# A change to a kernel

A Trainium2 kernel in Tile for eight cores. Each change is traced through the code before it is run; then its result is given, and at the end why.

## The inputs

From the reference program:

~~~python
kernel_name = 'mk_flamingo_gated_d1_seqx_r8_492b33'
~~~

The reference program's inputs, by name, type and shape, before any split over the cores:

~~~text
x: bfloat16 [16, 100, 128]
ctx_768: bfloat16 [16, 1444, 96]
g_xattn: bfloat16 [1]
g_ffn: bfloat16 [1]
L0_xattn_w_q: bfloat16 [128, 1024]
L0_xattn_w_k: bfloat16 [96, 1024]
L0_xattn_w_v: bfloat16 [96, 1024]
L0_xattn_w_o: bfloat16 [1024, 128]
L0_xattn_b_o: bfloat16 [128]
L0_ffn_norm1_w: bfloat16 [128]
L0_ffn_norm2_w: bfloat16 [128]
L0_ffn_wq: bfloat16 [128, 128]
L0_ffn_wk: bfloat16 [128, 128]
L0_ffn_wv: bfloat16 [128, 128]
L0_ffn_wo: bfloat16 [128, 128]
L0_ffn_router_w: bfloat16 [128, 8]
L0_ffn_sh_gate: bfloat16 [128, 256]
L0_ffn_sh_up: bfloat16 [128, 256]
L0_ffn_sh_down: bfloat16 [256, 128]
L0_ffn_e_gate: bfloat16 [8, 128, 256]
L0_ffn_e_up: bfloat16 [8, 128, 256]
L0_ffn_e_down: bfloat16 [8, 256, 128]
~~~

## The kernel

This version passes the check below. Parts that the changes do not touch are left out, as marked.

~~~python
import concourse.bass as bass
from concourse import mybir
AF = mybir.ActivationFunctionType
ALU = mybir.AluOpType
F32 = mybir.dt.float32
BF = mybir.dt.bfloat16
U32 = mybir.dt.uint32
I32 = mybir.dt.int32
NB, S, D = 2, 100, 128
KV, C = 1444, 96
NFULL = 11
KREM = KV - NFULL * 128
H, DH = 16, 64
NE, FF = 8, 256
PASSES = (((0, 768), (768, 1600)), ((0, 1152), (1152, 1600)))
RLO, RHI = 896, 704
PRIO = 600
UNIT = 1024
SCALE = float(DH) ** -0.5
SA_SCALE = 8.0 ** -0.5
SA_MAX = 50.0
SUM_LO, SUM_HI = 1e-30, 1e33
NCHK = 2 * (13 + H)
def input_shard_spec():
    m = ("core_a", "core_b", "hbm")
    return {"x": (m, None, None), "ctx_768": (m, None, None)}
def kernel(tc, ins, outs):
    nc = tc.nc
    out = outs[0]
    I = {k.replace("L0_", ""): v for k, v in ins.items()}
# ... lines 31 to 35 left out
    ):
        def W(shape, dt, name):
            return wp.tile(shape, dt, name=name)
        def T(shape, dt, name, bufs=2):
            return tp.tile(shape, dt, name=name, bufs=bufs)
        def bank2():
            return psp.tile([128, 2, 512], F32, name="sps", tag="S", bufs=2)
        def acc1():
            return psp.tile([128, 512], F32, name="accps", tag="A", bufs=2)
        def misc(dt=F32):
            return psp.tile([128, 512 if dt == F32 else 1024], dt, name="mps", tag="M", bufs=2)
        wz = W([128, 128], BF, "wz")
        nc.vector.memset(wz[:], 1.0)
        warm = W([128, 1], F32, "warm")
        nc.scalar.activation(warm[:], wz[:, 0:1], AF.Exp)
        def filler(ps, n, k=4):
            for _ in range(n):
                nc.tensor.matmul(ps[:, 0:128 * k], wz[:], wz[:].unsqueeze(1).broadcast_to([128, k, 128]), start=True,
                                 stop=True, skip_group_check=True)
# ... lines 55 to 67 left out
        ld = nc.sync.dma_start
        def load_ctx(b, c0, c1):
            ld(out=cx[b][:, c0:c1, :],
               in_=I["ctx_768"][b, 0:NFULL * 128, :].rearrange("(p c) d -> p c d", c=NFULL)[:, c0:c1, :])
        def load_rem(b):
            for o in (0, 64):
                ld(out=cr[b][o:o + KREM, :], in_=I["ctx_768"][b, NFULL * 128:KV, :])
# ... lines 75 to 111 left out
        VC, AC = nc.vector.tensor_copy, nc.scalar.copy
# ... lines 113 to 115 left out
        def lnstat(b):
            st = T([S, 6], F32, "stx")
            nc.vector.bn_stats(st[:], xs[:, b, :])
            nc.vector.bn_aggr(mvx[:, b, :], st[:])
            nc.vector.tensor_scalar(r0[:, b:b + 1], mvx[:, b, 1:2], 1e-5, None, ALU.add)
            nc.gpsimd.tensor_tensor(r0[:, b:b + 1], r0[:, b:b + 1], nhalf[0:S, 0:1], ALU.pow)
        def xpose(b):
            ps = misc(BF)
            xn = T([S, D], BF, "xn")
            nc.vector.tensor_scalar(xn[:], xs[:, b, :], mvx[:, b, 0:1], r0[:, b:b + 1], ALU.subtract, ALU.mult)
            nc.tensor.transpose(ps[:, 0:S], xn[:], ident[0:S, 0:S])
            VC(xT[:, b, :], ps[:, 0:S])
        wkT = W([128, 8, C], BF, "wkT")
        wvT = W([128, 8, C], BF, "wvT")
        def wT(src, t, j0, j1, eng):
            ps = misc(BF)
            for j in range(j0, j1):
                nc.tensor.transpose(ps[:, (j - j0) * C:(j - j0 + 1) * C], src[:, j * 128:(j + 1) * 128], ident[0:C, 0:C])
            eng(t[:, j0:j1, :].rearrange("p j c -> p (j c)"), ps[:, 0:(j1 - j0) * C])
        cT = [W([C, NFULL * 128 + 64], BF, f"cT{b}") for b in range(NB)]
        def ctxT(b, c0, c1, eng):
            ps = misc(BF)
            for c in range(c0, c1):
                nc.tensor.transpose(ps[0:C, (c - c0) * 128:(c - c0 + 1) * 128], cx[b][:, c, :], ident[:])
            n = (c1 - c0) * 128
            if c1 == NFULL:
                nc.tensor.transpose(ps[0:C, n:n + KREM], cr[b][0:KREM, :], ident[0:KREM, 0:KREM])
                nc.tensor.transpose(ps[0:C, n + KREM:n + 64], cr[b][0:64 - KREM, :], ident[0:64 - KREM, 0:64 - KREM])
                n += 64
            eng(cT[b][:, c0 * 128:c0 * 128 + n], ps[0:C, 0:n])
        qT = W([128, 8, NB, S], BF, "qT")
        qp = [W([C, H, S], BF, f"qp{b}") for b in range(NB)]
        def qstep(b, u, pss, engs):
            n = 4 // len(engs)
            for i, eng in enumerate(engs):
                for k in range(n):
                    j = u * 4 + i * n + k
                    nc.tensor.matmul(pss[i][:, k * S:(k + 1) * S], wq[:, j * 128:(j + 1) * 128], xT[:, b, :],
                                     start=(k == 0), stop=(k == n - 1), skip_group_check=True)
            for i, eng in enumerate(engs):
                j = u * 4 + i * n
                eng(qT[:, j:j + n, b, :], pss[i][:, 0:n * S].rearrange("p (j s) -> p j s", j=n))
        def qprime(b, u, pss, ea, eb):
            for k in range(4):
                for i in range(2):
                    j = u * 4 + k
                    nc.tensor.matmul(pss[i][0:C, k * S:(k + 1) * S], wkT[64 * i:64 * i + 64, j, :],
                                     qT[64 * i:64 * i + 64, j, b, :], start=(k == 0), stop=(k == 3),
                                     skip_group_check=True)
            dst = qp[b][:, u * 8:(u + 1) * 8, :].rearrange("p (k i) s -> p i k s", i=2)
            for i, eng in ((0, ea), (1, eb)):
                eng(dst[:, i], pss[i][0:C, 0:400].rearrange("p (k s) -> p k s", k=4))
# ... lines 168 to 187 left out
        v9 = [W([S, H, 9], BF, f"v9{b}") for b in range(NB)]
        def prep_ca(b):
            nc.gpsimd.memset(ca[b][:, :, 96:98], 1.0)
            nc.gpsimd.memset(car[b][:], 0.0)
            nc.gpsimd.tensor_copy(ca[b][:, 0:4, 0:C], cx[b][:, 0:4, :])
            nc.gpsimd.tensor_copy(ca[b][:, 4:NFULL, 0:C], cx[b][:, 4:NFULL, :])
            for k, o in enumerate((0, 64)):
                nc.gpsimd.memset(car[b][o:o + KREM, k, 96:97], 1.0)
                nc.gpsimd.tensor_copy(car[b][o:o + KREM, k, 0:C], cr[b][o:o + KREM, :])
        prep_ca(0)
        chk = W([128, NCHK], F32, "chk")
# ... lines 199 to 201 left out
        ones = W([128, 1], BF, "ones")
# ... lines 203 to 213 left out
        n12f = W([D, 2], F32, "n12f")
# ... lines 215 to 219 left out
        def gates():
            with tc.issue_after(main["exp"].ins):
                nc.scalar.activation(g[:], gb[:], AF.Tanh)
            bog = W([S, D], F32, "bog")
            nc.gpsimd.tensor_scalar(bog[:], bo[:], g[0:S, 0:1], 0.0, ALU.mult, ALU.add)
            for b in range(NB):
                nc.gpsimd.tensor_tensor(xb[:, b, :], bog[:], xs[:, b, :], ALU.add)
# ... lines 227 to 258 left out
        PR = [W([128, RLO], BF, f"PR{b}") for b in range(NB)]
        x1s = [W([S, D], F32, f"x1s{b}") for b in range(NB)]
        class Pass:
            def __init__(self, b, i):
                self.b, self.i = b, i
                self.q0, self.q1 = PASSES[b][i]
                self.nq = self.q1 - self.q0
                ntile = (self.nq + 127) // 128
                self.starts = [min(t * 128, self.nq - 128) for t in range(ntile)]
                self.P = self.acc = None
                self.done = 0
                total = NFULL * self.nq
                self.units = [(self, p, min(UNIT, total - p)) for p in range(0, total, UNIT)]
                if i == 0:
                    self.units.append((self, -1, RLO))
            def emit_s(self, pos, n):
                b, nq, q0 = self.b, self.nq, self.q0
                qf = qp[b][:].rearrange("p h s -> p (h s)")
                ps = bank2()
                if pos < 0:
                    for a in range(0, RLO, 512):
                        e = min(RLO, a + 512)
                        for o, q in ((0, 0), (64, RHI)):
                            nc.tensor.matmul(ps[o:o + 64, a // 512, 0:e - a], cT[b][:, NFULL * 128:NFULL * 128 + 64],
                                             qf[:, q + a:q + e], start=True, stop=True, skip_group_check=True)
                    return ps
                if self.P is None:
                    self.P = pp.tile([128, NFULL * 1152], BF, name="P", bufs=2)
                a = pos
                while a < pos + n:
                    c = a // nq
                    e = min((c + 1) * nq, pos + n, pos + ((a - pos) // 512 + 1) * 512)
                    o = a - pos
                    nc.tensor.matmul(ps[:, o // 512, o % 512:o % 512 + e - a], cT[b][:, c * 128:(c + 1) * 128],
                                     qf[:, q0 + a - c * nq:q0 + e - c * nq], start=True, stop=True,
                                     skip_group_check=True)
                    a = e
                return ps
            def emit_exp(self, ps, pos, n):
                dst = PR[self.b][:] if pos < 0 else self.P[:, pos:pos + n]
                return nc.scalar.activation(dst, ps[:].rearrange("p a b -> p (a b)")[:, 0:n], AF.Exp, scale=SCALE)
            def pv(self, c):
                first = self.acc is None
                if first:
                    self.acc = [acc1() for _ in range((len(self.starts) + 4) // 5)]
                    if self.i == 1 and c == 0:
                        self.pv_(NFULL, True, False)
                        first = False
                self.pv_(c, first, c == (NFULL if self.i == 0 else NFULL - 1))
            def pv_(self, c, first, last):
                b, nq = self.b, self.nq
                for t, s0 in enumerate(self.starts):
                    if c < NFULL:
                        lhs, rhs = self.P[:, c * nq + s0:c * nq + s0 + 128], ca[b][:, c, 0:97]
                    else:
                        q = self.q0 + s0
                        hi = q + 128 > RLO
                        lhs = PR[b][:, q - RHI:q - RHI + 128] if hi else PR[b][:, q:q + 128]
                        rhs = car[b][:, int(hi), 0:97]
                    nc.tensor.matmul(self.acc[t // 5][:, (t % 5) * 97:(t % 5) * 97 + 97], lhs, rhs,
                                     start=(first and t % 5 == 0), stop=last, skip_group_check=True)
            def pv_upto(self, pos):
                while self.done < NFULL and (self.done + 1) * self.nq <= pos:
                    self.pv(self.done)
                    self.done += 1
            def finish(self):
                self.pv_upto(NFULL * self.nq)
                if self.i == 0:
                    self.pv(NFULL)
                with tc.high_priority(offset=PRIO):
                    self.norm()
            def norm(self):
                c0 = self.b * 13 + (0 if self.i == 0 else 13 - len(self.starts))
                rc = chk[:, c0:c0 + len(self.starts)]
                ont = T([128, 10, C], BF, "ont")
                ntile = len(self.starts)
                for k in range((ntile + 4) // 5):
                    m = min(5, ntile - 5 * k)
                    av = self.acc[k][:, 0:485].rearrange("p (t c) -> p t c", c=97)[:, 0:m]
                    nc.vector.reciprocal(rc[:, 5 * k:5 * k + m], av[:, :, 96])
                    nc.vector.tensor_tensor(ont[:, 5 * k:5 * k + m, :], av[:, :, 0:C],
                                            rc[:, 5 * k:5 * k + m].unsqueeze(2).broadcast_to([128, m, C]), ALU.mult)
                self.ont = ont
            def outT(self, last=False):
                with tc.high_priority(offset=PRIO):
                    self.outT_(last)
            def outT_(self, last):
                b, ont, ntile = self.b, self.ont, len(self.starts)
                of = oT[b][:].rearrange("p h s -> p (h s)")
                for k in range((ntile + 4) // 5):
                    tps = misc(BF)
                    ts = self.starts[5 * k:5 * k + 5]
                    for t, s0 in enumerate(ts):
                        nc.tensor.transpose(tps[0:C, s0 - ts[0]:s0 - ts[0] + 128], ont[:, 5 * k + t, :], ident[:])
                    n = ts[-1] + 128 - ts[0]
                    o = self.q0 + ts[0]
                    if last:
                        m = n // 2
                        AC(of[:, o:o + m], tps[0:C, 0:m])
                        VC(of[:, o + m:o + n], tps[0:C, m:n])
                    else:
                        VC(of[:, o:o + n], tps[0:C, 0:n])
        def x1_steps(b, h0, h1, base, dst, step=16):
            ps = misc()
            for h in range(h0, h1):
                nc.tensor.matmul(ps[0:S, 0:D], oT[b][:, h, :], wvo[:, h, :], start=(h == h0), stop=(h == h1 - 1))
                if h % step == step - 1 and h < h1 - 1:
                    yield
            nc.vector.scalar_tensor_tensor(dst, ps[0:S, 0:D], g[0:S, 0:1], base, ALU.mult, ALU.add)
        def x1_part(*args):
            for _ in x1_steps(*args):
                pass
        res = [W([S, D], BF, f"res{b}") for b in range(NB)]
        x1 = [W([S, D], F32, f"x1_{b}") for b in range(NB)]
        X = [W([S, D], F32, f"X_{b}") for b in range(NB)]
        X2 = [W([S, D], F32, f"X2_{b}") for b in range(NB)]
        x1p = [W([S, D], F32, f"x1p_{b}") for b in range(NB)]
        h2T = [W([D, S], BF, f"h2T{b}") for b in range(NB)]
        def safe_scores(pA, qx, kT, k):
            r = 32 * k
            ps = misc()
            for j in range(4):
                nc.tensor.matmul(ps[0:S, j * S:(j + 1) * S], qx[r:r + 32, j, :], kT[r:r + 32, :], start=True, stop=True,
                                 tile_position=(r, 0), skip_group_check=True)
            sc = ps[0:S, 0:400].rearrange("p (j t) -> p j t", j=4)
            nm = T([S, 4], F32, "nm4")
            nc.vector.tensor_reduce(nm[:], sc, mybir.AxisListType.X, ALU.max)
            nc.vector.tensor_scalar(nm[:], nm[:], -SA_SCALE, None, ALU.mult)
            pS = T([S, 4, S], BF, "pS")
            for j in range(4):
                nc.scalar.activation(pS[:, j, :], sc[:, j, :], AF.Exp, scale=SA_SCALE, bias=nm[:, j:j + 1])
            ps = misc(BF)
            for j in range(4):
                nc.tensor.transpose(ps[0:S, j * S:(j + 1) * S], pS[:, j, :], ident[0:S, 0:S])
            VC(pA[:, 4 * k:4 * k + 4, :].rearrange("p j s -> p (j s)"), ps[0:S, 0:400])
        def safe_cross(b, h):
            ps, pt = bank2(), misc()
            for n in range(2):
                nc.tensor.matmul(ps[0:S, n, :], qp[b][:, h, :], cT[b][:, n * 512:(n + 1) * 512], start=True, stop=True,
                                 skip_group_check=True)
            nc.tensor.matmul(pt[0:S, 0:KV - 1024], qp[b][:, h, :], cT[b][:, 1024:KV], start=True, stop=True)
            sa, sb = ps[0:S].rearrange("p a b -> p (a b)"), pt[0:S, 0:KV - 1024]
            m2 = T([S, 2], F32, "m2")
            nc.vector.reduce_max(m2[:, 0:1], sa, axis=mybir.AxisListType.X)
            nc.vector.reduce_max(m2[:, 1:2], sb, axis=mybir.AxisListType.X)
            nm = T([S, 1], F32, "nm1")
            nc.vector.tensor_scalar(nm[:], m2[:, 0:1], m2[:, 1:2], -SCALE, ALU.max, ALU.mult)
            P = T([S, KV], BF, "Psafe", 1)
            nc.scalar.activation(P[:, 0:1024], sa, AF.Exp, scale=SCALE, bias=nm[:])
            nc.scalar.activation(P[:, 1024:KV], sb, AF.Exp, scale=SCALE, bias=nm[:])
            PT = T([128, NFULL + 1, S], BF, "PTsafe", 1)
            for c0, c1 in ((0, 6), (6, NFULL + 1)):
                ps = misc(BF)
                for c in range(c0, c1):
                    n = min(128, KV - c * 128)
                    nc.tensor.transpose(ps[0:n, (c - c0) * S:(c - c0 + 1) * S], P[:, c * 128:c * 128 + n], ident[0:S, 0:S])
                m = c1 - c0 - (c1 > NFULL)
                VC(PT[:, c0:c0 + m, :].rearrange("p c s -> p (c s)"), ps[:, 0:m * S])
                if c1 > NFULL:
                    VC(PT[0:KREM, NFULL, :], ps[0:KREM, m * S:(m + 1) * S])
            ps = misc()
            for c in range(NFULL):
                nc.tensor.matmul(ps[0:S, 0:97], PT[:, c, :], ca[b][:, c, 0:97], start=(c == 0), stop=False)
            nc.tensor.matmul(ps[0:S, 0:97], PT[0:KREM, NFULL, :], car[b][0:KREM, 0, 0:97], start=False, stop=True)
            rr = T([S, 1], F32, "rsafe")
            nc.vector.reciprocal(rr[:], ps[0:S, 96:97])
            o = T([S, C], BF, "osafe")
            nc.vector.tensor_scalar(o[:], ps[0:S, 0:C], rr[:], None, ALU.mult)
            ps = misc(BF)
            nc.tensor.transpose(ps[0:C, 0:S], o[:], ident[0:S, 0:S])
            VC(oT[b][:, h, :], ps[0:C, 0:S])
        def ffn_head(b, heads=(0, H), base=None, safe=False):
            yield from x1_steps(b, heads[0], heads[1], xb[:, b, :] if base is None else base, x1[b][:], 4)
            st = T([S, 6], F32, "stf")
            nc.vector.bn_stats(st[:], x1[b][:])
# ... lines 434 to 437 left out
            pw = nc.gpsimd.tensor_tensor(rr[:, 0:1], rr[:, 0:1], nhalf[0:S, 0:1], ALU.pow)
            nc.vector.tensor_scalar(rr[:, 1:2], mv[:, 1:2], 1e-5, None, ALU.add)
            with tc.issue_after(pw.ins):
                nc.gpsimd.tensor_tensor(rr[:, 1:2], rr[:, 1:2], nhalf[0:S, 0:1], ALU.pow)
# ... lines 442 to 448 left out
            hT = T([D, S], BF, "hT")
            nc.vector.tensor_scalar(hT[:], ps[:, 0:S], n12f[:, 0:1], None, ALU.mult)
            yield
            psq = misc()
            for j in range(4):
                nc.tensor.matmul(psq[:, j * S:(j + 1) * S], wqm[:, j, :], hT[:], start=True, stop=True, skip_group_check=True)
            ps = misc()
            nc.tensor.matmul(ps[:, 0:S], fw["wk"][:], hT[:], start=True, stop=True, skip_group_check=True)
            nc.tensor.matmul(ps[0:S, 128:256], hT[:], fw["wv"][:], start=True, stop=True, skip_group_check=True)
            qx = T([D, 4, S], BF, "qx")
            kT = T([D, S], BF, "kT")
            qf = qx[:].rearrange("p j s -> p (j s)")
            VC(qf, psq[:, 0:400])
            VC(kT[:], ps[:, 0:S])
            VC(v9[b][:, :, 0:8], ps[0:S, 128:256].rearrange("p (h e) -> p h e", h=H))
            yield
            yield
            yield
            yield
            pA = T([S, H, S], BF, "pA")
            def score(dst, k):
                r = 32 * k
                nc.tensor.matmul(dst, kT[r:r + 32, :], qx[r:r + 32].rearrange("p j s -> p (j s)"),
                                 start=True, stop=True, tile_position=(r, 0))
            def expo(k0, n, src):
                nc.scalar.activation(pA[:, k0 * 4:(k0 + n) * 4, :].rearrange("p (k j) s -> p k (j s)", k=n), src,
                                     AF.Exp, scale=SA_SCALE, bias=samax[0:S, :])
            if safe:
                for k in range(4):
                    safe_scores(pA, qx, kT, k)
            else:
                for k0 in (0, 2):
                    pss = [misc(), misc()]
# ... lines 482 to 489 left out
            for h in range(H):
                nc.tensor.matmul(ps[0:S, h * 9:(h + 1) * 9], pA[:, h, :], v9[b][:, h, :], start=(h == 0), stop=(h == H - 1),
                                 skip_group_check=True)
                if h % 4 == 3:
                    yield
            av = ps[0:S, 0:H * 9].rearrange("p (h e) -> p h e", e=9)
            rs = chk[0:S, 26 + b * H:26 + (b + 1) * H]
            nc.vector.reciprocal(rs, av[:, :, 8])
            cc = T([S, H, 8], BF, "cc")
# ... lines 499 to 503 left out
            ccT = T([D, S], BF, "ccT")
            VC(ccT[:], ps[:, 0:S])
            yield
            ps = misc()
# ... lines 508 to 510 left out
            ss = T([S, 1], F32, "ss")
            nc.vector.scalar_tensor_tensor(sq[:], X2[b][:], 1.0, X2[b][:], ALU.mult, ALU.mult, accum_out=ss[:])
            r2 = T([S, 1], F32, "r2")
            nc.vector.tensor_scalar(r2[:], ss[:], 1.0 / D, 1e-6, ALU.mult, ALU.add)
            pw = nc.gpsimd.tensor_tensor(r2[:], r2[:], nhalf[0:S, 0:1], ALU.pow)
            with tc.issue_after(pw.ins):
                nc.gpsimd.tensor_scalar(x1p[b][:], X2[b][:], g[0:S, 1:2], 0.0, ALU.mult, ALU.add)
# ... lines 518 to 520 left out
            h2 = T([S, D], BF, "h2")
            nc.vector.tensor_scalar(h2[:], X2[b][:], r2[:], None, ALU.mult)
            ps = misc(BF)
            nc.tensor.transpose(ps[:, 0:S], h2[:], ident[0:S, 0:S])
            nc.vector.tensor_scalar(h2T[b][:], ps[:, 0:S], n12f[:, 1:2], None, ALU.mult)
            yield
        def gate_up(b, ps, e):
            for w, o in ((eg, 0), (eu, 200)):
                for f in range(2):
                    nc.tensor.matmul(ps[:, o + f * S:o + (f + 1) * S], w[:, e, f * 128:(f + 1) * 128], h2T[b][:],
                                     start=True, stop=True, skip_group_check=True)
        class Router:
            def __init__(self, b, hw):
                self.hw = hw
                self.ps = misc()
                nc.tensor.matmul(self.ps[0:S, 0:NE], h2T[b][:], rw[:], start=True, stop=True)
            def top(self):
                lg = self.ps[0:S, 0:NE]
                self.m8 = T([S, 8], F32, "m8")
                nc.vector.max(self.m8[:], lg)
                self.dd = T([S, 8], F32, "dd")
                nc.vector.tensor_scalar(self.dd[:], self.m8[:], self.m8[:, 0:1], None, ALU.subtract)
            def index(self):
                ix = T([S, 8], U32, "ix")
                nc.vector.max_index(ix[:], self.m8[:], self.ps[0:S, 0:NE])
                ixf = T([S, 2], F32, "ixf")
                nc.gpsimd.tensor_copy(ixf[:], ix[:, 0:2])
                cw = T([S, 2, NE], F32, "cw")
                for k in range(2):
                    nc.gpsimd.tensor_scalar(cw[:, k, :], iota8[:], ixf[:, k:k + 1], self.hw, ALU.is_equal, ALU.mult)
                self.cs = T([S, 2, NE], F32, "cs")
                nc.gpsimd.tensor_tensor(self.cs[:, 0, :], cw[:, 1, :], cw[:, 0, :], ALU.add)
                nc.gpsimd.tensor_tensor(self.cs[:, 1, :], cw[:, 1, :], cw[:, 0, :], ALU.subtract)
            def exps(self, by_tanh):
                self.ee = T([S, 8], F32, "ee")
                self.se = T([S, 1], F32, "se")
                if by_tanh:
                    self.td = T([S, 8], F32, "td")
                    nc.scalar.activation(self.td[:], self.dd[:], AF.Tanh, scale=0.5)
                else:
                    nc.scalar.activation(self.ee[:], self.dd[:], AF.Exp, accum_out=self.se[:])
            def exps2(self):
                tr = T([S, 8], F32, "tr")
                nc.vector.tensor_scalar(tr[:], self.td[:], -1.0, 1.0, ALU.mult, ALU.add)
                nc.vector.reciprocal(tr[:], tr[:])
                nc.vector.scalar_tensor_tensor(self.ee[:], self.td[:], 1.0, tr[:], ALU.add, ALU.mult, accum_out=self.se[:])
            def gap(self):
                ri = T([S, 1], F32, "ri")
                nc.vector.reciprocal(ri[:], self.se[:])
                dl = T([S, 1], F32, "dl")
                nc.vector.tensor_scalar(dl[:], self.ee[:, 1:2], -1.0, ri[:], ALU.add, ALU.mult)
                self.wt = T([S, 1], F32, "wt")
                nc.scalar.activation(self.wt[:], dl[:], AF.Tanh, scale=0.5)
            def combine(self, cb):
                nc.vector.scalar_tensor_tensor(cb[:], self.cs[:, 1, :], self.wt[:], self.cs[:, 0, :], ALU.mult, ALU.add)
        class Moe:
            def __init__(self, b):
                self.b = b
                self.hid = W([128, NE + 1, 2, S], BF, f"hid{b}")
                self.ys = W([S, NE, D], BF, f"ys{b}")
                self.ps, self.sg = {}, {}
            def gu(self, e, n, alloc):
                t = alloc()
                self.ps[e] = t if n == 2 else t[:, 0:512].unsqueeze(1)
                for k in range(n):
                    gate_up(self.b, self.ps[e][:, k, :], e + k)
            def act(self, e, n, fn, **kw):
                self.sg[e] = T([128, n, 2 * S], BF, f"sg{n}", 4)
                nc.scalar.activation(self.sg[e][:], self.ps[e][:, 0:n, 0:200], fn, **kw)
            def hv(self, e, n):
                return self.hid[:, e:e + n].rearrange("p e f s -> p e (f s)")
            def mul_tanh(self, e, n):
                ga = T([128, n, 2 * S], BF, f"ga{n}", 2)
                nc.vector.scalar_tensor_tensor(ga[:], self.sg[e][:], 1.0, self.ps[e][:, 0:n, 0:200], ALU.add, ALU.mult)
                nc.vector.scalar_tensor_tensor(self.hv(e, n), ga[:], 0.5, self.ps[e][:, 0:n, 200:400], ALU.mult, ALU.mult)
            def mul(self, e, n):
                nc.vector.tensor_tensor(self.hv(e, n), self.sg[e][:], self.ps[e][:, 0:n, 200:400], ALU.mult)
            def down(self, e0, n):
                ps = misc()
                for k in range(n):
                    for f in range(2):
                        nc.tensor.matmul(ps[0:S, k * D:(k + 1) * D], self.hid[:, e0 + k, f, :], ed[:, e0 + k, f, :],
                                         start=(k == 0 and f == 0), stop=(k == n - 1 and f == 1), skip_group_check=True)
                return ps
            def scale_dve(self, e0, n, ps, cb):
                nc.vector.tensor_tensor(self.ys[:, e0:e0 + n, :], ps[0:S, 0:n * D].rearrange("p (e d) -> p e d", e=n),
                                        cb[:, e0:e0 + n].unsqueeze(2).broadcast_to([S, n, D]), ALU.mult)
            def scale_act(self, e0, n, ps, cb):
                for e in range(n):
                    nc.scalar.mul(self.ys[:, e0 + e, :], ps[0:S, e * D:(e + 1) * D], cb[:, e0 + e:e0 + e + 1])
            def total(self, last):
                b = self.b
                ps = acc1()
                def shared():
                    for f in range(2):
                        nc.tensor.matmul(ps[0:S, 0:D], self.hid[:, NE, f, :], ed[:, NE, f, :],
                                         start=(f == 0 and not last), stop=(f == 1 and last))
                if not last:
                    shared()
                for e in range(NE):
                    nc.tensor.matmul(ps[0:S, 0:D], ident[0:S, 0:S], self.ys[:, e, :], start=(last and e == 0),
                                     stop=(e == NE - 1 and not last))
                if last:
                    shared()
                nc.vector.scalar_tensor_tensor(res[b][:], ps[0:S, 0:D], g[0:S, 1:2], x1p[b][:], ALU.mult, ALU.add)
        cbs = {}
        def route(b):
            r = Router(b, 0.5)
            r.top()
            r.exps(False)
            r.index()
            r.gap()
            if b not in cbs:
                cbs[b] = W([S, NE], F32, f"cb{b}")
            r.combine(cbs[b])
        def check_sums():
            ok = T([128, NCHK], F32, "ok")
            nc.vector.tensor_scalar(ok[:], chk[:], 1.0 / SUM_HI, None, ALU.is_ge)
            ok2 = T([128, NCHK], F32, "ok2")
            cnt = T([128, 1], F32, "cnt")
            nc.vector.scalar_tensor_tensor(ok2[:], chk[:], 1.0 / SUM_LO, ok[:], ALU.is_le, ALU.mult, accum_out=cnt[:])
            cntb = T([128, 1], BF, "cntb")
            VC(cntb[:], cnt[:])
            ps = acc1()
            nc.tensor.matmul(ps[0:1, 0:1], cntb[:], ones[:], start=True, stop=True)
            bad = W([1, 1], I32, "bad")
            nc.vector.tensor_scalar(bad[:], ps[0:1, 0:1], float(128 * NCHK), None, ALU.not_equal)
            return bad
        def recompute(m0):
            for b in range(NB):
                for h in range(H):
                    safe_cross(b, h)
                for _ in ffn_head(b, safe=True):
                    pass
            route(0)
            for e in range(0, NE + 1, 2):
                n = 2 if e < NE else 1
                m0.gu(e, n, bank2 if n == 2 else misc)
                m0.act(e, n, AF.Silu)
                m0.mul(e, n)
            m0.scale_dve(0, 4, m0.down(0, 4), cbs[0])
            nc.scalar.activation(warm[0:S, :], m0.ys[:, 3, 0:1], AF.Silu)
        def tail():
            m0, m1 = Moe(0), Moe(1)
            with tc.manual_schedule():
                bad = tail_a(m0)
            PEe, ACTe, DVEe, POOLe = (mybir.EngineType.PE, mybir.EngineType.Activation, mybir.EngineType.DVE,
                                      mybir.EngineType.Pool)
            v = nc.values_load(bad[0:1, 0:1], engines=[PEe, ACTe, DVEe, POOLe], min_val=0, max_val=1)
            with tc.If(v > 0, preferred_fallthrough_block=False) as cmp:
                recompute(m0)
                tail_b(m0, m1)
            with cmp.Else():
                with tc.manual_schedule():
                    tail_b(m0, m1)
        def tail_a(m0):
            b = 1
            p = passes[3]
            fps = acc1()
            p.finish()
            filler(fps, 2)
            of = oT[b][:].rearrange("p h s -> p (h s)")
            ta, tb = misc(BF), misc(BF)
            for t, dst in ((0, ta[0:C, 0:128]), (1, ta[0:C, 128:256]), (2, tb[0:C, 0:128]), (3, tb[0:C, 64:192])):
                nc.tensor.transpose(dst, p.ont[:, t, :], ident[:])
            AC(of[:, p.q0:p.q0 + 256], ta[0:C, 0:256])
            VC(of[:, p.q0 + 256:p.q1], tb[0:C, 0:192])
            filler(fps, 2)
            x1_part(b, 11, H, x1s[1][:], x1[b][:])
            m0.gu(0, 2, bank2)
            m0.gu(2, 2, bank2)
            m0.act(0, 2, AF.Tanh, scale=0.5)
            m0.act(2, 2, AF.Tanh, scale=0.5)
            st = T([S, 6], F32, "stf")
            nc.vector.bn_stats(st[:], x1[b][:])
            mv = T([S, 2], F32, "mvf")
            nc.vector.bn_aggr(mv[:], st[:])
            rr = T([S, 2], F32, "rr")
            nc.vector.tensor_scalar(rr[:, 0:1], mv[:, 1:2], 1.0 + 1e-6, 1e-11, ALU.mult, ALU.add)
            nc.gpsimd.tensor_tensor(rr[:, 0:1], rr[:, 0:1], nhalf[0:S, 0:1], ALU.pow)
            nc.vector.tensor_scalar(rr[:, 1:2], mv[:, 1:2], 1e-5, None, ALU.add)
            nc.gpsimd.tensor_tensor(rr[:, 1:2], rr[:, 1:2], nhalf[0:S, 0:1], ALU.pow)
            filler(fps, 4)
            hh = T([S, D], BF, "hh")
            nc.vector.tensor_scalar(hh[:], x1[b][:], mv[:, 0:1], rr[:, 0:1], ALU.subtract, ALU.mult)
            ps = misc(BF)
            nc.tensor.transpose(ps[:, 0:S], hh[:], ident[0:S, 0:S])
            hT = T([D, S], BF, "hT")
            nc.vector.tensor_scalar(hT[:], ps[:, 0:S], n12f[:, 0:1], None, ALU.mult)
            filler(fps, 1)
            pq = [acc1(), misc()]
            for j in range(4):
                nc.tensor.matmul(pq[j // 2][:, (j % 2) * S:(j % 2 + 1) * S], wqm[:, j, :], hT[:], start=True, stop=True,
                                 skip_group_check=True)
            ps = misc()
            nc.tensor.matmul(ps[:, 0:S], fw["wk"][:], hT[:], start=True, stop=True, skip_group_check=True)
            nc.tensor.matmul(ps[0:S, 128:256], hT[:], fw["wv"][:], start=True, stop=True, skip_group_check=True)
            qx = T([D, 4, S], BF, "qx")
            kT = T([D, S], BF, "kT")
            AC(qx[:, 0:2].rearrange("p j s -> p (j s)"), pq[0][:, 0:200])
            VC(qx[:, 2:4].rearrange("p j s -> p (j s)"), pq[1][:, 0:200])
            AC(kT[:], ps[:, 0:S])
            VC(v9[b][:, :, 0:8], ps[0:S, 128:256].rearrange("p (h e) -> p h e", h=H))
            filler(fps, 1)
            pA = T([S, H, S], BF, "pA")
            pss = [acc1(), acc1(), misc(), misc()]
            for k in range(4):
                r = 32 * k
                nc.tensor.matmul(pss[k][0:S, 0:400], kT[r:r + 32, :], qx[r:r + 32].rearrange("p j s -> p (j s)"),
                                 start=True, stop=True, tile_position=(r, 0))
            for k in range(4):
                nc.scalar.activation(pA[:, k * 4:k * 4 + 4, :].rearrange("p j s -> p (j s)"), pss[k][0:S, 0:400],
                                     AF.Exp, scale=SA_SCALE, bias=samax[0:S, :])
            if k == 3:
                m0.gu(4, 2, bank2)
            nc.scalar.activation(warm[0:S, :], pA[:, H - 1, S - 1:S], AF.Silu)
            nc.vector.tensor_scalar(X[b][:], x1[b][:], mv[:, 0:1], rr[:, 1:2], ALU.subtract, ALU.mult)
            m0.mul_tanh(0, 2)
            m0.mul_tanh(2, 2)
            m0.act(4, 2, AF.Silu)
            ps = acc1()
            for h in range(H):
                nc.tensor.matmul(ps[0:S, h * 9:(h + 1) * 9], pA[:, h, :], v9[b][:, h, :], start=(h == 0), stop=(h == H - 1),
                                 skip_group_check=True)
            av = ps[0:S, 0:H * 9].rearrange("p (h e) -> p h e", e=9)
            rs = chk[0:S, 26 + b * H:26 + (b + 1) * H]
            nc.vector.reciprocal(rs, av[:, :, 8])
            cc = T([S, H, 8], BF, "cc")
            nc.vector.tensor_tensor(cc[:], av[:, :, 0:8], rs.unsqueeze(2).broadcast_to([S, H, 8]), ALU.mult)
            m0.gu(6, 2, bank2)
            m0.act(6, 2, AF.Silu)
            ps = misc(BF)
            nc.tensor.transpose(ps[:, 0:S], cc[:].rearrange("p h e -> p (h e)"), ident[0:S, 0:S])
            ccT = T([D, S], BF, "ccT")
            VC(ccT[:], ps[:, 0:S])
            m0.gu(8, 1, acc1)
            m0.act(8, 1, AF.Silu)
            bad = check_sums()
            ps = misc()
            nc.tensor.matmul(ps[0:S, 0:D], ccT[:], fw["wo"][:], start=True, stop=True)
            nc.vector.tensor_tensor(X2[b][:], ps[0:S, 0:D], X[b][:], ALU.add)
            sq = T([S, D], F32, "sq")
            ss = T([S, 1], F32, "ss")
            nc.vector.scalar_tensor_tensor(sq[:], X2[b][:], 1.0, X2[b][:], ALU.mult, ALU.mult, accum_out=ss[:])
            r2 = T([S, 1], F32, "r2")
            nc.vector.tensor_scalar(r2[:], ss[:], 1.0 / D, 1e-6, ALU.mult, ALU.add)
            nc.gpsimd.tensor_tensor(r2[:], r2[:], nhalf[0:S, 0:1], ALU.pow)
            nc.gpsimd.tensor_scalar(x1p[b][:], X2[b][:], g[0:S, 1:2], 0.0, ALU.mult, ALU.add)
            nc.gpsimd.tensor_tensor(x1p[b][:], x1p[b][:], x1[b][:], ALU.add)
            m0.mul(4, 2)
            da = m0.down(0, 4)
            m0.scale_act(0, 4, da, cbs[0])
            filler(acc1(), 2)
            h2 = T([S, D], BF, "h2")
            nc.vector.tensor_scalar(h2[:], X2[b][:], r2[:], None, ALU.mult)
            ps = misc(BF)
            nc.tensor.transpose(ps[:, 0:S], h2[:], ident[0:S, 0:S])
            m0.mul(6, 2)
            nc.vector.tensor_scalar(h2T[b][:], ps[:, 0:S], n12f[:, 1:2], None, ALU.mult)
            m0.mul(8, 1)
            return bad
        def tail_b(m0, m1):
            b = 1
            r = Router(b, 0.5)
            m1.gu(0, 2, bank2)
            r.top()
            r.exps(True)
            m1.act(0, 2, AF.Silu)
            m0.scale_act(4, 4, m0.down(4, 4), cbs[0])
            m1.gu(2, 2, bank2)
            r.index()
            r.exps2()
            m1.act(2, 2, AF.Silu)
            r.gap()
            m1.mul(0, 2)
            cb = T([S, NE], F32, "cbt")
            r.combine(cb)
            m0.total(False)
            m1.gu(4, 2, bank2)
            m1.act(4, 2, AF.Silu)
            m1.mul(2, 2)
            m1.gu(6, 2, bank2)
            m1.act(6, 2, AF.Silu)
            m1.gu(8, 1, acc1)
            m1.act(8, 1, AF.Silu)
            da = m1.down(0, 4)
            m1.mul(4, 2)
            m1.scale_act(0, 4, da, cb)
            db = m1.down(4, 2)
            m1.mul(6, 2)
            m1.scale_dve(4, 2, db, cb)
            m1.mul(8, 1)
            db = m1.down(6, 2)
            m1.scale_dve(6, 2, db, cb)
            m1.total(True)
        def gather(b):
            every = W([S, 8, D], BF, f"every{b}")
            with tc.collective(replica_groups=[list(range(8))], shared_outs=[every[:]], sems=1) as cc_:
                (recv,) = cc_.sems
                cc_.remote_dma_broadcast_einops(every[:], res[b][:], remote_sem=recv, repeat="R p f -> S p R f")
                cc_.wait_inc(recv, 16, acquire=[every[:]])
            nc.sync.dma_start(out=out[:, :, :].rearrange("(r b) s d -> b s r d", b=NB)[b], in_=every[:])
        passes = [Pass(b, i) for b in range(NB) for i in range(2)]
        units = [u for p in passes for u in p.units]
        pend = {}
        bg = prep()
        def S_(k):
            if k < len(units):
                p, pos, n = units[k]
                pend[k] = p.emit_s(pos, n)
        def bg_ffn0():
            yield from x1_steps(0, 0, 7, xb[:, 0, :], x1s[0][:], 4)
            yield
            yield
            yield
            yield from ffn_head(0, (7, H), x1s[0][:])
            route(0)
            yield
        with tc.manual_schedule(engines={mybir.EngineType.PE}):
            S_(0)
            S_(1)
            late = []
            next(bg)
            next(bg)
            for k, (p, pos, n) in enumerate(units):
                main["exp"] = p.emit_exp(pend.pop(k), pos, n)
                if k + 2 < len(units) and units[k + 2][0].b != p.b:
# ... lines 848 to 850 left out
                if p.b:
                    next(bg, None)
                for f in late:
                    f()
                late = []
                if k and units[k - 1][0] is not p:
                    q = units[k - 1][0]
                    q.finish()
                    late.append(q.outT)
                    if q is passes[1]:
                        bg = bg_ffn0()
                    if q is passes[2]:
                        late.append(lambda: x1_part(1, 0, 11, xb[:, 1, :], x1s[1][:]))
                elif k:
                    u = units[k - 1]
                    p.pv_upto(u[1] + u[2] if u[1] >= 0 else 10 ** 9)
                next(bg, None)
        with tc.manual_schedule(engines={mybir.EngineType.PE}):
            for _ in bg:
                pass
# ... lines 871 to 874 left out
~~~

## The check

Each version is built for the chip and then run in the instruction-level simulator with its race detector on. The run must end, and the outputs must be finite and agree with the reference within bounds. A version can fail by a data race, a semaphore race, a deadlock, NaN or inf, wrong values, a read of memory that it has not written, or a refusal by the build. The simulator fills memory that was never written with NaN and refuses most reads of bytes that still belong to an earlier tile. Tile gives a tile its slot at its first write; tiles of one tag take their slots in the order in which the code first writes them, while other ready work may be reordered; a deadlock over slots is found when the kernel is built. The race detector takes semaphore waits and drains, with what follows from them, as order. Queue order serves between TensorE's matmuls and transposes, except in the row-tile case below; on another engine it does not order a compute instruction's write after an earlier compute instruction's read, whatever the distance. It also counts as data races, when nothing orders them, two engines on one PSUM bank and 32-partition quadrant, reads included; two matmuls from different row tiles of one tiling mode into one bank and quadrant; and two Pool instructions in which different Q7 cores both read or both write the same 16 partitions, the cores being counted from each operand's start partition. A wait on an engine's compute instruction covers its earlier compute instructions. Most reads of SBUF or PSUM bytes last written under another tensor's name are refused, padding included.

## Change 1, to the kernel above

~~~diff
--- before.py
+++ after.py
@@ -392,20 +392,20 @@
                 nc.tensor.transpose(ps[0:S, j * S:(j + 1) * S], pS[:, j, :], ident[0:S, 0:S])
             VC(pA[:, 4 * k:4 * k + 4, :].rearrange("p j s -> p (j s)"), ps[0:S, 0:400])
         def safe_cross(b, h):
-            ps, pt = bank2(), misc()
-            for n in range(2):
-                nc.tensor.matmul(ps[0:S, n, :], qp[b][:, h, :], cT[b][:, n * 512:(n + 1) * 512], start=True, stop=True,
-                                 skip_group_check=True)
-            nc.tensor.matmul(pt[0:S, 0:KV - 1024], qp[b][:, h, :], cT[b][:, 1024:KV], start=True, stop=True)
-            sa, sb = ps[0:S].rearrange("p a b -> p (a b)"), pt[0:S, 0:KV - 1024]
-            m2 = T([S, 2], F32, "m2")
-            nc.vector.reduce_max(m2[:, 0:1], sa, axis=mybir.AxisListType.X)
-            nc.vector.reduce_max(m2[:, 1:2], sb, axis=mybir.AxisListType.X)
+            parts = []
+            for ps, c0 in ((acc1(), 0), (misc(), 512), (misc(), 1024)):
+                c1 = min(KV, c0 + 512)
+                nc.tensor.matmul(ps[0:S, 0:c1 - c0], qp[b][:, h, :], cT[b][:, c0:c1], start=True, stop=True)
+                parts.append((ps[0:S, 0:c1 - c0], c0, c1))
+            m3 = T([S, 3], F32, "m3")
+            for k, (sc, c0, c1) in enumerate(parts):
+                nc.vector.reduce_max(m3[:, k:k + 1], sc, axis=mybir.AxisListType.X)
             nm = T([S, 1], F32, "nm1")
-            nc.vector.tensor_scalar(nm[:], m2[:, 0:1], m2[:, 1:2], -SCALE, ALU.max, ALU.mult)
+            nc.vector.reduce_max(nm[:], m3[:], axis=mybir.AxisListType.X)
+            nc.vector.tensor_scalar(nm[:], nm[:], -SCALE, None, ALU.mult)
             P = T([S, KV], BF, "Psafe", 1)
-            nc.scalar.activation(P[:, 0:1024], sa, AF.Exp, scale=SCALE, bias=nm[:])
-            nc.scalar.activation(P[:, 1024:KV], sb, AF.Exp, scale=SCALE, bias=nm[:])
+            for sc, c0, c1 in parts:
+                nc.scalar.activation(P[:, c0:c1], sc, AF.Exp, scale=SCALE, bias=nm[:])
             PT = T([128, NFULL + 1, S], BF, "PTsafe", 1)
             for c0, c1 in ((0, 6), (6, NFULL + 1)):
                 ps = misc(BF)
@@ -579,6 +579,10 @@
                 self.hid = W([128, NE + 1, 2, S], BF, f"hid{b}")
                 self.ys = W([S, NE, D], BF, f"ys{b}")
                 self.ps, self.sg = {}, {}
+            def twin(self):
+                m = object.__new__(Moe)
+                m.b, m.hid, m.ys, m.ps, m.sg = self.b, self.hid, self.ys, {}, {}
+                return m
             def gu(self, e, n, alloc):
                 t = alloc()
                 self.ps[e] = t if n == 2 else t[:, 0:512].unsqueeze(1)
@@ -633,33 +637,36 @@
             if b not in cbs:
                 cbs[b] = W([S, NE], F32, f"cb{b}")
             r.combine(cbs[b])
-        def check_sums():
-            ok = T([128, NCHK], F32, "ok")
-            nc.vector.tensor_scalar(ok[:], chk[:], 1.0 / SUM_HI, None, ALU.is_ge)
-            ok2 = T([128, NCHK], F32, "ok2")
-            cnt = T([128, 1], F32, "cnt")
-            nc.vector.scalar_tensor_tensor(ok2[:], chk[:], 1.0 / SUM_LO, ok[:], ALU.is_le, ALU.mult, accum_out=cnt[:])
-            cntb = T([128, 1], BF, "cntb")
-            VC(cntb[:], cnt[:])
+        cnt = W([128, 2], BF, "cnt")
+        def count_sums(k, c0, c1):
+            ok = T([128, c1 - c0], F32, f"ok{k}")
+            nc.vector.tensor_scalar(ok[:], chk[:, c0:c1], 1.0 / SUM_HI, None, ALU.is_ge)
+            ok2 = T([128, c1 - c0], F32, f"okk{k}")
+            nc.vector.scalar_tensor_tensor(ok2[:], chk[:, c0:c1], 1.0 / SUM_LO, ok[:], ALU.is_le, ALU.mult,
+                                           accum_out=cnt[:, k:k + 1])
+        def check_counts():
             ps = acc1()
-            nc.tensor.matmul(ps[0:1, 0:1], cntb[:], ones[:], start=True, stop=True)
+            for k in range(2):
+                nc.tensor.matmul(ps[0:1, 0:1], cnt[:, k:k + 1], ones[:], start=(k == 0), stop=(k == 1))
+            return ps
+        def set_bad(ps):
             bad = W([1, 1], I32, "bad")
             nc.vector.tensor_scalar(bad[:], ps[0:1, 0:1], float(128 * NCHK), None, ALU.not_equal)
             return bad
-        def recompute(m0):
-            for b in range(NB):
+        def recompute(m0, m1):
+            for b, m in ((0, m0.twin()), (1, m1.twin())):
                 for h in range(H):
                     safe_cross(b, h)
                 for _ in ffn_head(b, safe=True):
                     pass
-            route(0)
-            for e in range(0, NE + 1, 2):
-                n = 2 if e < NE else 1
-                m0.gu(e, n, bank2 if n == 2 else misc)
-                m0.act(e, n, AF.Silu)
-                m0.mul(e, n)
-            m0.scale_dve(0, 4, m0.down(0, 4), cbs[0])
-            nc.scalar.activation(warm[0:S, :], m0.ys[:, 3, 0:1], AF.Silu)
+                route(b)
+                for e in range(NE + 1):
+                    m.gu(e, 1, misc)
+                    m.act(e, 1, AF.Silu)
+                    m.mul(e, 1)
+                for e in (0, 4):
+                    m.scale_dve(e, 4, m.down(e, 4), cbs[b])
+                m.total(False)
         def tail():
             m0, m1 = Moe(0), Moe(1)
             with tc.manual_schedule():
@@ -668,10 +675,10 @@
                                       mybir.EngineType.Pool)
             v = nc.values_load(bad[0:1, 0:1], engines=[PEe, ACTe, DVEe, POOLe], min_val=0, max_val=1)
             with tc.If(v > 0, preferred_fallthrough_block=False) as cmp:
-                recompute(m0)
-                tail_b(m0, m1)
+                recompute(m0, m1)
             with cmp.Else():
                 with tc.manual_schedule():
+                    tail_h2(m0)
                     tail_b(m0, m1)
         def tail_a(m0):
             b = 1
@@ -707,6 +714,7 @@
             nc.tensor.transpose(ps[:, 0:S], hh[:], ident[0:S, 0:S])
             hT = T([D, S], BF, "hT")
             nc.vector.tensor_scalar(hT[:], ps[:, 0:S], n12f[:, 0:1], None, ALU.mult)
+            count_sums(0, 0, 26 + H)
             filler(fps, 1)
             pq = [acc1(), misc()]
             for j in range(4):
@@ -731,54 +739,64 @@
             for k in range(4):
                 nc.scalar.activation(pA[:, k * 4:k * 4 + 4, :].rearrange("p j s -> p (j s)"), pss[k][0:S, 0:400],
                                      AF.Exp, scale=SA_SCALE, bias=samax[0:S, :])
-            if k == 3:
-                m0.gu(4, 2, bank2)
+            ps = acc1()
+            filler(ps, 2)
+            def av_heads(h0, h1):
+                for h in range(h0, h1):
+                    nc.tensor.matmul(ps[0:S, h * 9:(h + 1) * 9], pA[:, h, :], v9[b][:, h, :], start=(h == 0),
+                                     stop=(h == H - 1), skip_group_check=True)
+            av_heads(0, 8)
+            m0.gu(4, 2, bank2)
             nc.scalar.activation(warm[0:S, :], pA[:, H - 1, S - 1:S], AF.Silu)
             nc.vector.tensor_scalar(X[b][:], x1[b][:], mv[:, 0:1], rr[:, 1:2], ALU.subtract, ALU.mult)
             m0.mul_tanh(0, 2)
             m0.mul_tanh(2, 2)
             m0.act(4, 2, AF.Silu)
-            ps = acc1()
-            for h in range(H):
-                nc.tensor.matmul(ps[0:S, h * 9:(h + 1) * 9], pA[:, h, :], v9[b][:, h, :], start=(h == 0), stop=(h == H - 1),
-                                 skip_group_check=True)
+            av_heads(8, H)
+            t8 = acc1()
+            filler(t8, 1)
             av = ps[0:S, 0:H * 9].rearrange("p (h e) -> p h e", e=9)
             rs = chk[0:S, 26 + b * H:26 + (b + 1) * H]
             nc.vector.reciprocal(rs, av[:, :, 8])
             cc = T([S, H, 8], BF, "cc")
             nc.vector.tensor_tensor(cc[:], av[:, :, 0:8], rs.unsqueeze(2).broadcast_to([S, H, 8]), ALU.mult)
-            m0.gu(6, 2, bank2)
-            m0.act(6, 2, AF.Silu)
+            filler(t8, 2)
             ps = misc(BF)
             nc.tensor.transpose(ps[:, 0:S], cc[:].rearrange("p h e -> p (h e)"), ident[0:S, 0:S])
+            count_sums(1, 26 + H, NCHK)
             ccT = T([D, S], BF, "ccT")
             VC(ccT[:], ps[:, 0:S])
-            m0.gu(8, 1, acc1)
-            m0.act(8, 1, AF.Silu)
-            bad = check_sums()
+            filler(t8, 1)
             ps = misc()
             nc.tensor.matmul(ps[0:S, 0:D], ccT[:], fw["wo"][:], start=True, stop=True)
             nc.vector.tensor_tensor(X2[b][:], ps[0:S, 0:D], X[b][:], ALU.add)
+            bad = set_bad(check_counts())
             sq = T([S, D], F32, "sq")
             ss = T([S, 1], F32, "ss")
             nc.vector.scalar_tensor_tensor(sq[:], X2[b][:], 1.0, X2[b][:], ALU.mult, ALU.mult, accum_out=ss[:])
             r2 = T([S, 1], F32, "r2")
             nc.vector.tensor_scalar(r2[:], ss[:], 1.0 / D, 1e-6, ALU.mult, ALU.add)
             nc.gpsimd.tensor_tensor(r2[:], r2[:], nhalf[0:S, 0:1], ALU.pow)
+            m0.mul(4, 2)
+            m0.r2 = r2
+            return bad
+        def tail_h2(m0):
+            b, r2 = 1, m0.r2
             nc.gpsimd.tensor_scalar(x1p[b][:], X2[b][:], g[0:S, 1:2], 0.0, ALU.mult, ALU.add)
             nc.gpsimd.tensor_tensor(x1p[b][:], x1p[b][:], x1[b][:], ALU.add)
-            m0.mul(4, 2)
+            m0.gu(6, 2, bank2)
+            m0.act(6, 2, AF.Silu)
+            m0.gu(8, 1, acc1)
+            m0.act(8, 1, AF.Silu)
             da = m0.down(0, 4)
             m0.scale_act(0, 4, da, cbs[0])
-            filler(acc1(), 2)
             h2 = T([S, D], BF, "h2")
             nc.vector.tensor_scalar(h2[:], X2[b][:], r2[:], None, ALU.mult)
             ps = misc(BF)
             nc.tensor.transpose(ps[:, 0:S], h2[:], ident[0:S, 0:S])
+            nc.vector.tensor_scalar(h2T[b][:], ps[:, 0:S], n12f[:, 1:2], None, ALU.mult)
             m0.mul(6, 2)
-            nc.vector.tensor_scalar(h2T[b][:], ps[:, 0:S], n12f[:, 1:2], None, ALU.mult)
             m0.mul(8, 1)
-            return bad
         def tail_b(m0, m1):
             b = 1
             r = Router(b, 0.5)
~~~

### Trace

1. The diff, hunk by hunk.
   - `safe_cross`: one two-bank S tile plus one M tile become one A and two M tiles; `m2` becomes `m3` [S,3].
   - `Moe.twin`: a second object over the same `hid` and `ys`.
   - `check_sums` splits into `count_sums`, `check_counts` and `set_bad`; `cnt` becomes a W tile [128,2] BF.
   - `recompute` now runs both batches through `total`, using M tiles for the experts and a new `cb1`.
   - `tail`: the If branch drops `tail_b`; the Else branch gains `tail_h2`.
   - `tail_a`: `count_sums(0, ...)` is added, the attention-value heads are split around `gu(4)`, and `t8` and fillers are added on tag A.
   - `gu(6)`, `gu(8)`, `down(0,4)`, h2 and the `x1p` work move to `tail_h2`; `r2` crosses the branch as `m0.r2`.

2. `safe_cross` columns. The trips are c0 = 0, 512, 1024 with widths 512, 512, 420. Each fits one bank of 512 fp32, which the Trainium skill gives as the limit of one matmul. `cT` has 11*128+64 = 1472 columns, so 1444 is in range. The maximum over three columns is `reduce_max(nm, m3)`, all three written in the loop above it. It is then scaled by -SCALE, the same value as before.

3. Can three live score tiles starve? They take A:1 and M:2, and M has two slots. All three are read by `reduce_max`, then by the exps; no further M tile is needed until the first `misc(BF)` transpose, which follows the exps. Both M slots come free without any later M write. No cycle.

4. `twin` and expert tiles. `m.gu(e, 1, misc)` gives `t[:, 0:512].unsqueeze(1)`, and `gate_up` writes columns 0 to 399. `act(e,1)` reads 0:200 and `mul` reads 200:400, both written. Experts 0 to 8 fill `hid`; `down(0,4)` and `down(4,4)` use 4*128 = 512 columns, and `ys` 0 to 7 are all set before `total(False)`. That one opens with `shared()` on expert 8 (start at f=0) and closes at e=7. `x1p[b]` and `h2T[b]` come from `ffn_head`, partly left out, though the printed lines show both writes.

5. `cb1` and `res`. In `recompute`, `route(1)` creates `cb1` and combines into it before `scale_dve`. Both branches write `res[0]` and `res[1]`: If through the twins, Else through `m0.total` and `m1.total` in `tail_b`. `gather` has a writer on either side.

6. Count arithmetic. NCHK = 2*(13+16) = 58. The first range is 0:42: norm columns 0 to 25 and batch 0's sums 26 to 41. Tiles per pass are 6, 7, 9, 4, so 13 per batch. The second is 42:58, batch 1's sums, counted after `reciprocal(rs, ...)`. At `count_sums(0)` the last `norm` is done through `p.finish()`, and batch 0's head ran in `bg`. The initial fill of `chk` is left out and unchanged.

7. `cnt` as bf16. Per partition the counts are at most 42 and 16, exact in bf16. The matmul has start at k=0 and stop at k=1 on one PSUM element: 42*128+16*128 = 7424 = 128*58, exact in fp32, so `bad` is right. Is a bf16 `accum_out` legal? The Trainium skill on DVE state says accumulator reads reject int32; it names no ban on bf16. A builder check on low-precision accumulation could object, and whether the left-out `with` head has a permission for it is not visible. This remains a risk, not a finding.

8. Tag A in `tail_a`. The sequence is pass 3's acc, `fps`, `pq[0]`, `pss[0]`, `pss[1]`, `ps`, `t8`, then the counts tile. `ps` is first written by `filler(ps, 2)` and waits for a score bank read by exp 0. `t8` waits for the other, read by exp 1. Both exps precede in ACT order and need no later PE work. The counts tile needs `ps` after `cc`, or `t8` after its last filler; both precede it on PE or DVE.

9. Filler in the `ps` bank. It leaves 128s in columns 0:512 with bits set. Head 0 has `start=True`, which clears the bank's bits on its quadrants; heads 1 to 15 then overwrite their own columns. `gu(4)` between heads 7 and 8 goes to an S bank, so those bits stay. The closure `av_heads` reads `ps` late, but `av_heads(8, H)` runs before `ps = misc(BF)`. Correct bank.

10. Does PE hang at `gu(4)`? Slots S0 and S1 hold `gu(0)` and `gu(2)`. `gu(4)` waits for `mul_tanh(0,2)`, whose DVE predecessors are `count_sums(0)`, the copies and `X`; none needs PE work after `gu(4)`. ACT's `act(4)` follows the exps. Heads 8 to 15 then run, and `reciprocal` follows `mul_tanh(2,2)`. No cycle.

11. `tail_h2`. `gu(6)` takes the S slot freed by `mul_tanh(2,2)`. `mul(4,2)` stays in `tail_a`, so no S tile is live across the branch. `gu(8)` takes A. `down(0,4)` reads `hid` 0 to 3, written by the two `mul_tanh` calls. The transpose uses the second M slot. `Router` then takes an M slot freed by `scale_act` or the h2T write. `m1.gu(2)` needs S from `mul(6)`, which precedes `tail_b`'s DVE work.

12. `r2` across the branch. It is written by DVE and Pool in `tail_a` and read only in Else. Tag "r2" has two slots, and `recompute` writes two more r2 tiles in If. With one slot still held, the other serves batch 0 and then, once read, batch 1; allocation is from free slots. `X2[1]` and `x1[1]` are fixed W tiles with their writers in `tail_a`.

13. Space, padded to 32 B. Gone, besides `m2`: ok and ok2 at 256*2 each, cnt and cntb at 64 each, 1152 B. New, besides `m3`, which pads to the same size as `m2`: ok0 and okk0 at 192*2 each, ok1 and okk1 at 64*2 each, cnt 32, cb1 32, 1088 B. It shrinks.

14. Weighing. Slots, counts, bits and writers all close. The riskiest new access is the bf16 `accum_out` in `cnt`: its values close by exact small integers, its legality only partly. Second is `r2` held over the If, closed by its second slot. Forecast: the version passes, with a build refusal as the main alternative.

Verdict before the run: it passes the check (chance of passing: 69 in 100).

### Result

The version passed the check.

## Why change 1 passed

A near version deadlocked:

~~~text
concourse.bass_interp.DeadlockException: Deadlock detected!
Tile sps_3404 (needed by I-3405, InstMatmult from kernel.py::530) is waiting for a slot of tag 'S' of pool 'ps' (bufs=2); all of that tag's slots are held by sps_3359, sps_3371.
If the tiles on a line above must be live at the same time, raise bufs= for their tag or give some of them another tag.
Core 0, ins I-3406, InstMatmult from kernel.py::530 deadlocked waiting for instruction I-3405, InstMatmult from kernel.py::530 to start in instruction I-3406
Core 0, ins I-3407, InstMatmult from kernel.py::530 deadlocked waiting for instruction I-3405, InstMatmult from kernel.py::530 to start in instruction I-3407
[cut]
~~~

From that version to this one (the hunks that bear on the fault; 2 others are left out):

~~~diff
--- before.py
+++ after.py
@@ -580,4 +580,8 @@
                 self.ys = W([S, NE, D], BF, f"ys{b}")
                 self.ps, self.sg = {}, {}
+            def twin(self):
+                m = object.__new__(Moe)
+                m.b, m.hid, m.ys, m.ps, m.sg = self.b, self.hid, self.ys, {}, {}
+                return m
             def gu(self, e, n, alloc):
                 t = alloc()
@@ -650,18 +654,18 @@
             nc.vector.tensor_scalar(bad[:], ps[0:1, 0:1], float(128 * NCHK), None, ALU.not_equal)
             return bad
-        def recompute(m0):
-            for b in range(NB):
+        def recompute(m0, m1):
+            for b, m in ((0, m0.twin()), (1, m1.twin())):
                 for h in range(H):
                     safe_cross(b, h)
                 for _ in ffn_head(b, safe=True):
                     pass
-            route(0)
-            for e in range(0, NE + 1, 2):
-                n = 2 if e < NE else 1
-                m0.gu(e, n, bank2 if n == 2 else misc)
-                m0.act(e, n, AF.Silu)
-                m0.mul(e, n)
-            m0.scale_dve(0, 4, m0.down(0, 4), cbs[0])
-            nc.scalar.activation(warm[0:S, :], m0.ys[:, 3, 0:1], AF.Silu)
+                route(b)
+                for e in range(NE + 1):
+                    m.gu(e, 1, misc)
+                    m.act(e, 1, AF.Silu)
+                    m.mul(e, 1)
+                for e in (0, 4):
+                    m.scale_dve(e, 4, m.down(e, 4), cbs[b])
+                m.total(False)
         def tail():
             m0, m1 = Moe(0), Moe(1)
@@ -672,6 +676,5 @@
             v = nc.values_load(bad[0:1, 0:1], engines=[PEe, ACTe, DVEe, POOLe], min_val=0, max_val=1)
             with tc.If(v > 0, preferred_fallthrough_block=False) as cmp:
-                recompute(m0)
-                tail_b(m0, m1)
+                recompute(m0, m1)
             with cmp.Else():
                 with tc.manual_schedule():
@@ -758,7 +761,5 @@
             cc = T([S, H, 8], BF, "cc")
             nc.vector.tensor_tensor(cc[:], av[:, :, 0:8], rs.unsqueeze(2).broadcast_to([S, H, 8]), ALU.mult)
-            m0.gu(6, 2, bank2)
-            m0.act(6, 2, AF.Silu)
-            filler(t8, 1)
+            filler(t8, 2)
             ps = misc(BF)
             nc.tensor.transpose(ps[:, 0:S], cc[:].rearrange("p h e -> p (h e)"), ident[0:S, 0:S])
@@ -778,4 +778,5 @@
             nc.vector.tensor_scalar(r2[:], ss[:], 1.0 / D, 1e-6, ALU.mult, ALU.add)
             nc.gpsimd.tensor_tensor(r2[:], r2[:], nhalf[0:S, 0:1], ALU.pow)
+            m0.mul(4, 2)
             m0.r2 = r2
             return bad
@@ -784,10 +785,12 @@
             nc.gpsimd.tensor_scalar(x1p[b][:], X2[b][:], g[0:S, 1:2], 0.0, ALU.mult, ALU.add)
             nc.gpsimd.tensor_tensor(x1p[b][:], x1p[b][:], x1[b][:], ALU.add)
+            m0.gu(6, 2, bank2)
+            m0.act(6, 2, AF.Silu)
+            m0.gu(8, 1, acc1)
+            m0.act(8, 1, AF.Silu)
             da = m0.down(0, 4)
             m0.scale_act(0, 4, da, cbs[0])
-            filler(acc1(), 2)
             h2 = T([S, D], BF, "h2")
             nc.vector.tensor_scalar(h2[:], X2[b][:], r2[:], None, ALU.mult)
-            m0.mul(4, 2)
             ps = misc(BF)
             nc.tensor.transpose(ps[:, 0:S], h2[:], ident[0:S, 0:S])
~~~

The riskiest place is Python state shared by two branches. `recompute` is traced before the Else arm, and `gu` and `act` store their tiles in `self.ps[e]` and `self.sg[e]`.

In the near version `recompute(m0)` ran `m0.gu(e, n, bank2 ...)`, so its tiles replaced `ps[4]` and `ps[6]`. The later `m0.mul(4, 2)` beside h2, and `m0.mul(6, 2)` a few lines below it, which the hunk printed there leaves unchanged, then named tiles of the If arm. A tile is released only after all its accessors, so both S slots stayed held when `tail_b`, still in the If arm, asked for another.

The ids fit, though the message does not say which `gu` calls made the two held tiles. A `gu` trip of two experts spans 12 ids (tile, eight matmuls, `sg` tile, activation, multiply), as from sps_3359 to sps_3371. Counting on through expert 8, `down`, `scale_dve`, the warm activation and the Router's tile and matmul reaches sps_3404 and I-3405: `m1.gu(0, 2, bank2)`.

Now `twin()` gives fresh dicts (`{}, {}`), `recompute` takes no S tile, the If arm has no `tail_b`, `m0.mul(4, 2)` ends inside `tail_a`, and `gu(6)` is made in the arm that reads it. The earlier kernel ran every `m0.mul` of `tail_a` before the If. The deciding rule is the code's dict sharing plus Tile's release rule; the message confirms the held slots.

On a chip. No chip run of this version is shown, and a pass in the simulator leaves that open.

The trace in hindsight. The forecast was right. Step 11 decided it: "`mul(4,2)` stays in `tail_a`, so no S tile is live across the branch". The counts recompute: 13 tiles per batch, 7424 = 128*58, 1152 B against 1088 B. What the trace missed is the trap itself: step 1 saw that `twin` shares `hid` and `ys`, but neither it nor step 4 asked why `ps` and `sg` are new, nor that tracing one arm can change what the other names. The result settles step 7's doubt, since the bf16 `accum_out` was accepted, and step 12's, since `r2` held over the If starved nothing. Steps 4 and 7 leaned on left-out lines (`ffn_head`, the kernel's opening).

To carry over. When work moves into one arm of an If, check each Python object that both arms use: tracing the first arm can overwrite its tile handles, and a reader in the second arm then keeps the first arm's slots held.
